# A change to a kernel

A Trainium2 kernel in raw Bass. Each change is traced through the code before it is run; then its result is given, and at the end why.

## The inputs

From the reference program:

~~~python
kernel_name = 'mk_macaron_d4_jaxref_r8_278f67'
~~~

The reference program's inputs, by name, type and shape:

~~~text
L0_attn_x: float32 [1, 2048, 128]
L0_attn_Wq: float32 [128, 1024]
L0_attn_Wk: float32 [128, 256]
L0_attn_Wv: float32 [128, 256]
L0_attn_Wconv: float32 [1536, 4]
L0_attn_Wa: float32 [128, 16]
L0_attn_Walpha: float32 [128, 16]
L0_attn_Wb: float32 [128, 4]
L0_attn_A_log: float32 [16]
L0_attn_dt_bias: float32 [16]
L0_attn_norm_w: float32 [64]
L0_attn_Wo: float32 [1024, 128]
L0_ffn_router_w: float32 [8, 128]
L0_ffn_router_b: float32 [8]
L0_ffn_expert_w: float32 [8, 128, 128]
L0_ffn_expert_b: float32 [8, 128]
L1_attn_W_in: float32 [128, 384]
L1_attn_b_in: float32 [384]
L1_attn_W_out: float32 [128, 128]
L1_attn_b_out: float32 [128]
L1_ffn_rw1: float32 [128, 128]
L1_ffn_rb1: float32 [128]
L1_ffn_rw2: float32 [128, 8]
L1_ffn_rb2: float32 [8]
L1_ffn_we1: float32 [8, 128, 512]
L1_ffn_be1: float32 [8, 512]
L1_ffn_we2: float32 [8, 512, 128]
L1_ffn_be2: float32 [8, 128]
L2_attn_guidance_trajectories: float32 [64, 128]
L2_ffn_router_gate: float32 [8, 128]
L2_ffn_w_gate: float32 [8, 512, 128]
L2_ffn_router_up: float32 [8, 128]
L2_ffn_w_up: float32 [8, 512, 128]
L2_ffn_router_down: float32 [8, 512]
L2_ffn_w_down: float32 [8, 128, 512]
L3_attn_a: float32 [128]
L3_attn_b: float32 [128]
L3_attn_w_out: float32 [128, 128]
L3_attn_b_out: float32 [128]
L3_ffn_router_w: float32 [128, 16]
L3_ffn_wg_r: float32 [16, 128, 32]
L3_ffn_wu_r: float32 [16, 128, 32]
L3_ffn_wd_r: float32 [16, 32, 128]
L3_ffn_wg_s: float32 [2, 128, 64]
L3_ffn_wu_s: float32 [2, 128, 64]
L3_ffn_wd_s: float32 [2, 64, 128]
~~~

## The kernel

This version passes the check below. Parts that the changes do not touch are left out, as marked.

~~~python
import numpy as np
import concourse.bass as bass
from concourse import mybir
from contextlib import ExitStack
F32 = mybir.dt.float32
BF16 = mybir.dt.bfloat16
ACT = mybir.ActivationFunctionType
ALU = mybir.AluOpType
AX = mybir.AxisListType
P = 128
D = 128
T = 2048
TB = 512
NB = T // TB
TPB = TB // P
# ... lines 16 to 20 left out
SLOT_TILES = 2 * TPB + EXPERTS - 1
# ... lines 22 to 25 left out
        self.sem, self.start = sem, LEAD
    def at(self, n):
        return n + (self.start + 1)
class Later:
    def __init__(self, counter, by):
        self.counter, self.by, self.sem = counter, by, counter.sem
    def at(self, n):
        return self.counter.at(n + self.by)
# ... lines 34 to 48 left out
        self.row_pair = [psum[:, b * TB:(b + 2) * TB] for b in (0, 6)]
# ... lines 50 to 74 left out
        self.k, self.xn, self.ring, self.early, self.apart = k, xn, ring, early, apart
        self.bank0, self.bank1, self.ln = k.bank[centre_bank], k.bank[variance_bank], ln
        self.square, self.sd = st("ln_square", [P, TB]), st("ln_sd", [P, P])
        self.centred = Later(k.counter(ln + "_centred"), later)
        self.squared = Later(k.counter(ln + "_squared"), later)
        self.variance = Later(k.counter(ln + "_variance"), later)
        self.deviation = Later(k.counter(ln + "_deviation"), later)
        self.inverted = Later(k.counter(ln + "_inverted"), later)
        self.spread = Later(k.counter(ln + "_spread"), later)
# ... lines 84 to 160 left out
        for i, (router, tokens) in enumerate(layers):
# ... lines 162 to 270 left out
    def act_rows(self, act, n, kept=0):
# ... lines 272 to 393 left out
class LinearDispatch:
# ... lines 395 to 506 left out
        at = (i * TPB + j) * ROUTERS + r
        return bass.IndirectOffsetOnAxis(ap=self.d.row[:, n, at:at + 1], axis=0)
    def pool_scatter(self, pool, n, first=0, end=4 * TPB, when=None):
# ... lines 510 to 512 left out
        for step in range(first, end):
# ... lines 514 to 516 left out
            pool.indirect_dma_start(k.linear_rows[r][n % 2][:, :], self.row(n, r, i, j),
                                            k.desk.tokens[:, n % 2, j, :], None).then_inc(self.put[r][n % 2].sem, 16)
# ... lines 519 to 525 left out
        self.both, self.chosen_slot = (t(n, [P, 2, G, E]) for n in ("both", "chosen_slot"))
# ... lines 527 to 541 left out
        self.both, self.chosen_slot = (t(n, [P, 2, TPB, E]) for n in ("both", "chosen_slot"))
# ... lines 543 to 550 left out
        self.tokens = t("tokens", [P, 2, TPB, D])
class Leftover:
    def __init__(self, k, gather, mix, turn, add, added, passed):
        self.k, self.gather, self.mix, self.turn, self.add, self.added, self.passed = k, gather, mix, turn, add, added, passed
# ... lines 555 to 579 left out
class Ahead:
    def __init__(self, k, st, stage, w, loaded, xn=None, banks=(1,), later=NB, norm_later=NB, centre_bank=0, bank=1, copied_later=0,
# ... lines 582 to 584 left out
        self.kept = self.weights.first_row if self.weights else 0
# ... lines 586 to 588 left out
        self.norm = Norm(k, st, self.xn, variance_bank=banks[0], later=norm_later, early=(stage in ("A1", "L1", "L2")),
                         centre_bank=centre_bank, copied_later=copied_later)
        self.second = Norm(k, st, self.xn, variance_bank=banks[1], later=norm_later, centre_bank=centre_bank if apart is None else apart,
                           early=(stage in ("L1", "L2")), copied_later=copied_later, apart=apart is not None) if len(banks) > 1 else None
# ... lines 593 to 603 left out
    def pe(self, pe, step, n=0):
        if step == "centre":
            self.norm.pe_centre(pe, n)
        elif step == "variance":
            self.norm.pe_variance(pe, n)
        elif step == "spread":
            self.norm.pe_spread(pe, n)
        elif self.route is None:
            return
        elif step == "hidden" and self.stage == "L1":
            pe.wait_ge(self.k.loaded, self.loaded)
            pe.wait_ge(self.norm.normed.sem, self.norm.normed.at(0))
            pe.matmul(self.k.bank[1][:, :], self.w["rw1"], self.xn[:, 0:TB], start=True, stop=True).then_inc(self.r_pre.sem, 1)
        elif step == "tokens":
            self.route.pe_tokens(pe, 0, self.token_bank, self.xn)
        elif step == "logits" and self.stage == "L1":
            pe.wait_ge(self.r_hid.sem, self.r_hid.at(0))
            self.route.pe_logits(pe, self.w["rw2"], lambda j: self.hidden[:, j * P:(j + 1) * P])
        elif step == "logits" and self.stage == "L2":
            pe.wait_ge(self.k.loaded, self.loaded)
            pe.wait_ge(self.norm.normed.sem, self.norm.normed.at(0))
            self.route.pe_logits(pe, self.w["router_gate_up"], lambda j: self.xn[:, j * P:(j + 1) * P])
        elif step == "logits":
            pe.wait_ge(self.k.loaded, self.loaded)
            pe.wait_ge(self.norm.normed.sem, self.norm.normed.at(0))
            self.route.pe_logits(pe, (self.w["router"], lambda j: self.xn[:, j * P:(j + 1) * P]))
        elif step == "by_token":
            self.route.pe_by_token(pe, 0)
        elif step == "turn" and self.stage in ("L1", "L2"):
            self.route.pe_rank(pe, 0)
        elif step == "turn":
            self.route.pe_turn_back(pe, 0)
    def act(self, act, step, n=0):
        if step == "square":
            self.norm.act_square(act, n)
        elif step == "deviation":
            self.norm.act_deviation(act, n)
        elif self.route is None:
            return
        elif step == "hidden" and self.stage == "L1":
            act.wait_ge(self.r_pre.sem, self.r_pre.at(0))
            act.activation(self.hidden[:, :], self.k.bank[1][:, :], ACT.Silu, bias=self.w["rb1"]).then_inc(self.r_hid.sem, 1)
        elif step == "tokens":
            self.route.act_tokens(act, 0, self.token_bank)
        elif step == "logits":
            self.route.act_logits_out(act, 0)
        elif step == "exp":
            self.route.act_exp(act, 0)
        elif step == "rows" and self.stage not in ("L1", "L2"):
            self.route.act_rows(act, 0, self.kept)
# ... lines 654 to 665 left out
    def dve(self, dve, step, n=0):
        if step == "invert":
            self.norm.dve_invert(dve, n)
        elif step == "norm":
            self.norm.dve_norm(dve, n, scale=self.scale)
        elif self.route is None:
            return
        elif step == "choose":
            self.route.dve_choose(dve, 0)
        elif step == "weigh":
            self.route.dve_weigh(dve, 0)
        elif step == "place" and self.stage in ("L1", "L2"):
            self.route.dve_place(dve, 0)
# ... lines 679 to 699 left out
    def dve(self, dve):
        k, left = self.k, self.expert_b
        dve.wait_ge(self.weights_here, 16)
        for part in range(3):
            dve.tensor_copy(k.expert_b_parts[:, part, :], left)
            dve.drain()
            if part < 2:
                dve.tensor_tensor(self.bias_rest[:, :], left, k.expert_b_parts[:, part, :], ALU.subtract)
                dve.drain()
                left = self.bias_rest[:, :]
        dve.tensor_copy(k.ident_bf[:, :], k.ident)
        dve.wait_ge(self.select_here, 16)
        self.cast(dve, "selector8")
        dve.drain()
# ... lines 714 to 742 left out
def load_meanwhile(k, block, loads, then=None):
# ... lines 744 to 752 left out
def top1_ffn(k, w, loads=(), begun=False, follows=None, opening=None):
    nc, E = k.nc, 8
    with ExitStack() as s:
# ... lines 756 to 759 left out
        norm = Norm(k, st, xn, variance_bank=5)
        route = Route(k, st, "route", E, 1, 1, "all", rows, bias=w["router_b"])
        spread, scale, used = (k.counter(x) for x in ("spread", "scaled", "expert_used"))
# ... lines 763 to 768 left out
        ahead = follows(k, st, later=NB, banks=(5,)) if follows else None
# ... lines 770 to 778 left out
        def _(pe):
# ... lines 780 to 800 left out
            def put_weights(m):
# ... lines 802 to 806 left out
                pe.matmul(spread_to[m % 3], k.selector[E][:, e, :], rows[:, n * TB:(n + 1) * TB],
                          start=True, stop=True).then_inc(spread.sem, 1)
# ... lines 809 to 875 left out
        def _(dve):
# ... lines 877 to 886 left out
            def scale_input(m):
                n = m // E
                dve.wait_ge(spread.sem, spread.at(m))
# ... lines 890 to 919 left out
def sorted_silu_ffn(k, w, loads=(), begun=None, follows=None, leave=False):
    nc, C = k.nc, 4
    TILES, RING, LAST, AHEAD = SLOT_TILES, 6, NB * SLOT_TILES - 1, 2
    HIDDEN = (0, 3, 4)
    with ExitStack() as s:
# ... lines 925 to 929 left out
        hidden = st("hidden", [P, len(HIDDEN), C, P])
# ... lines 931 to 933 left out
        norm = Norm(k, st, xn, early=True, centre_bank=5)
# ... lines 935 to 942 left out
        y_kept = [k.counter(f"y_kept_{g}") for g in range(4)]
# ... lines 944 to 947 left out
        ahead = follows(k, st, later=NB, centre_bank=5, copied_later=NB, token_bank=5) if follows else None
        early, linear = ahead and ahead.stage == "A1", ahead and ahead.stage == "L2"
        def dma(counter, n):
            return counter.start + 16 * n
# ... lines 952 to 954 left out
        def gather(pool, n, first=0, end=2 * TPB):
            if first == 0:
                for kept in y_kept:
                    pool.wait_ge(kept.sem, dma(kept, n + 1))
                pool.wait_ge(y_turned.sem, y_turned.at(n - 1))
            for i in range(first, end):
                pool.indirect_dma_start(back_of(n)[:, i // TPB, i % TPB, :], None, k.y_rows[n % 2][:, :],
                                        bass.IndirectOffsetOnAxis(ap=d.row[:, n, i:i + 1], axis=0)).then_inc(y_here.sem, 16)
        def mix(dve, n):
            dve.wait_ge(y_here.sem, dma(y_here, 8 * (n + 1)))
# ... lines 965 to 980 left out
        def _(sp):
# ... lines 982 to 988 left out
            def bring_slots(n, group):
                g, a, b = groups[group]
                if group == 0:
                    sp.wait_ge(put[n % 2].sem, dma(put[n % 2], 8 * (n // 2 + 1)))
# ... lines 993 to 996 left out
            def keep_y(n, group):
                g, a, b = groups[group]
                if n > 1 and group == 0:
                    sp.wait_ge(y_here.sem, dma(y_here, 8 * (n - 1)))
                sp.wait_ge(y_out.sem, y_out.at(n * TILES + b - 1))
                sp.dma_start(k.y_rows[n % 2][a * P:b * P, :].rearrange("(t p) d -> p t d", p=P), y[:, a:b, :]).then_inc(y_kept[g].sem, 16)
# ... lines 1003 to 1014 left out
            for n in range(NB):
                for m in range(TILES):
                    g = n * TILES + m
                    if g + RING <= LAST:
# ... lines 1019 to 1024 left out
                    if n + 1 < NB and m == 9:
                        for group in range(4):
                            bring_slots(n + 1, group)
                    if left and m % 3 == 2:
                        region, array = left.pop(0)
# ... lines 1030 to 1035 stand in the diff
        def _(pool):
            def scatter(n, first, end):
                if n > 1 and first == 0:
                    for here in slots_here:
                        pool.wait_ge(here.sem, dma(here, n - 1))
                route.pool_scatter(pool, n, first, end)
            def reached(n, m):
                pool.wait_ge(pre.sem, pre.at(n * TILES + m + AHEAD))
            if begun.scattered < 2 * TPB:
                route.pool_scatter(pool, 0, begun.scattered)
            for n in range(NB):
                for step in range(2 * TPB if n + 1 < NB else 0):
                    reached(n, 2 + step * 3 // 4)
                    scatter(n + 1, step, step + 1)
                for step in range(2 * TPB if n > 0 else 0):
                    reached(n, 9 + step * 3 // 4 if n + 1 < NB else 2 + step // 2 if linear else 3 + step)
# ... lines 1052 to 1060 stand in the diff
            def turn_tokens(n):
                pe.wait_ge(norm.normed.sem, norm.normed.at(n))
                route.pe_tokens(pe, n, k.bank[5], xn)
            def prepare(n, step):
                if step == "centre":
                    pe.wait_ge(tok_out.sem, tok_out.at(n - 1))
                    norm.pe_centre(pe, n)
                elif step == "variance":
                    pe.wait_ge(route.placed.sem, route.placed.at(n - 1))
                    norm.pe_variance(pe, n)
                elif step == "spread":
                    norm.pe_spread(pe, n)
                elif step == "hidden":
# ... lines 1074 to 1084 left out
            def turn_slots(n, group):
                g, a, b = groups[group]
                pe.wait_ge(slots_here[g].sem, dma(slots_here[g], n + 1))
# ... lines 1088 to 1091 left out
            def first_layer(g):
                n, m = g // TILES, g % TILES
                here = expert_here[g % RING]
                pe.wait_ge(here.sem, dma(here, g // RING + 1))
# ... lines 1096 to 1175 left out
        def _(act):
            def prepare(n, step):
# ... lines 1178 to 1184 left out
                elif step == "tokens":
                    if n > 1:
                        act.wait_ge(put[n % 2].sem, dma(put[n % 2], 8 * (n // 2)))
# ... lines 1188 to 1211 left out
            for n in range(NB):
                for m in range(TILES):
# ... lines 1214 to 1228 left out
                    if linear and n == NB - 1:
                        next_norm(0, {2: "logits", 4: "exp"}.get(m))
                        if m == 2:
                            act.wait_ge(put[0].sem, dma(put[0], 2 * TPB * NB // 2))
# ... lines 1233 to 1237 left out
        def _(dve):
# ... lines 1239 to 1247 left out
            def out_y(g):
                n, m = g // TILES, g % TILES
                dve.wait_ge(y_ready.sem, y_ready.at(g))
                if m % 4 == 0 and n > 0:
                    kept = y_kept[m // 4]
                    dve.wait_ge(kept.sem, dma(kept, n))
# ... lines 1254 to 1315 left out
def sorted_linear_ffn(k, w, loads=(), begun=None, follows=None, left=None):
    nc, C, HALVES, RING = k.nc, 4, 2 * TPB, 6
    TILES = ROUTERS * SLOT_TILES
# ... lines 1319 to 1321 left out
    with ExitStack() as s:
# ... lines 1323 to 1328 left out
        norm = Norm(k, st, xn, early=True, apart=True)
# ... lines 1330 to 1341 left out
        ahead = follows(k, st, later=0, banks=(7, 1), centre_bank=6, bank=7) if follows else None
        def dma(counter, n):
            return counter.start + 16 * n
# ... lines 1345 to 1368 left out
        def _(sp):
# ... lines 1370 to 1377 left out
            def store(n, m):
                i = n * TILES + m
                r, t = divmod(m, SLOT_TILES)
                if m == 0 and n > 1:
                    for j in range(2):
                        sp.wait_ge(gathered[j].sem, dma(gathered[j], 8 * (n - 1)))
# ... lines 1384 to 1405 left out
        def _(pool):
# ... lines 1407 to 1410 left out
            def scatter(n, when):
                if n > 1:
                    for here in slots_here[0] + slots_here[1]:
                        pool.wait_ge(here.sem, dma(here, n - 1))
                route.pool_scatter(pool, n, 0, 4 * TPB, when)
            def gather(n, when):
                step = 0
                for j, r in ((j, r) for j in range(TPB) for r in range(ROUTERS)):
                    if j == 0:
                        for i in range(RING):
                            upto = [t for t in range(SLOT_TILES * (r + 1)) if t % RING == i]
                            pool.wait_ge(stored[i].sem, dma(stored[i], n * TILES // RING + len(upto)))
                    if 4 * n + j > 1:
                        pool.wait_ge(inter_turned.sem, inter_turned.at(4 * n + j - 2))
                    for i in range(2):
                        when(step)
                        step += 1
                        pool.indirect_dma_start(back[:, j % 2, 2 * r + i, :], None, k.linear_y[r][n % 2][:, :],
                                                route.row(n, r, i, j)).then_inc(gathered[j % 2].sem, 16)
# ... lines 1430 to 1442 left out
        def _(pe):
# ... lines 1444 to 1448 left out
            def turn_slots(n, r, g):
                q = group_of(n, r, g)
                pe.wait_ge(slots_here[r][g].sem, dma(slots_here[r][g], n + 1))
# ... lines 1452 to 1617 left out
        def _(act):
# ... lines 1619 to 1623 left out
            def evict(n, m):
                i = n * TILES + m
                act.wait_ge(made.sem, made.at(i))
                if i >= RING:
                    act.wait_ge(stored[i % RING].sem, dma(stored[i % RING], i // RING))
# ... lines 1629 to 1812 left out
def shared_routed_ffn(k, w, loads=(), begun=None, follows=None):
    nc, C = k.nc, 4
    C1 = C + 1
    with ExitStack() as s:
# ... lines 1817 to 1821 left out
        hidden = local("hidden", [P, 2, TB])
        norm = Norm(k, st, xn, variance_bank=7)
# ... lines 1824 to 1832 left out
        ahead = follows(k, st, later=0, banks=(7,)) if follows else None
# ... lines 1834 to 1942 left out
        def _(dve):
            def hide(i):
# ... lines 1945 to 1952 left out
                dve.tensor_tensor(hidden[:, i % 2, :], gates, up_to[i % 2], ALU.mult).then_inc(inter_ready.sem, 1)
# ... lines 1954 to 1988 left out
        norm = Norm(k, st, driven, variance_bank=5)
# ... lines 1990 to 1992 left out
        ahead = follows(k, st, later=0, banks=(7, 7), centre_bank=3)
# ... lines 1994 to 2065 left out
def window_attention(k, w, follows=None):
    nc, G, NT = k.nc, 64, T // P
    V = P + G
    with ExitStack() as s:
# ... lines 2070 to 2091 left out
        ahead = follows(k, junk_st, later=0, norm_later=0, banks=(7, 7), centre_bank=6, bank=7, token_bank=6)
# ... lines 2093 to 2095 left out
        def two_banks(b, at=0):
# ... lines 2097 to 2102 left out
        def _(pe):
            def centre(b):
# ... lines 2105 to 2109 left out
            def project(b):
                if b == 0:
                    pe.wait_ge(guide_ready.sem, guide_ready.at(0))
                pe.wait_ge(deviation.sem, deviation.at(b))
# ... lines 2114 to 2137 left out
            def turn(b):
# ... lines 2139 to 2191 left out
        def _(act):
# ... lines 2193 to 2195 left out
            def deviate(b):
# ... lines 2197 to 2201 left out
                act.activation(of(rstd, b), of(var, b), ACT.Sqrt, scale=1.0 / D, bias=k.ln_eps[:, :]).then_inc(deviation.sem, 1)
# ... lines 2203 to 2251 left out
        def _(dve):
# ... lines 2253 to 2264 left out
            def normalise(b):
                dve.wait_ge(deviation.sem, deviation.at(b))
# ... lines 2267 to 2334 left out
            ahead.dve(dve, "choose")
            add_to_x(3)
            ahead.dve(dve, "weigh")
            ahead.dve(dve, "place")
# ... lines 2339 to 2342 left out
def softmax_attention(k, w, scratch, follows=None, left=None):
    nc = k.nc
    HEADS, HD, GH = 16, 8, 4
    GROUPS, KT, QB = HEADS // GH, T // P, NB
    STEPS = GROUPS * QB
# ... lines 2348 to 2355 stand in the diff
               27: ("v", 3, 0)}
    ITEMS = [("row", 0, 0), ("row", 0, 1), ("qk", 0, 0), ("qk", 0, 1), *ITEM_AT.values()]
    SPREAD_AT, MIX_AT, ADD_AT, INVERT_AT, NORM_AT = 13, 3, 6, 11, 14
    ROW_ITEMS = [(n, j) for kind, n, j in ITEMS if kind == "row"]
# ... lines 2360 to 2364 left out
    with ExitStack() as s:
        st = lambda name, shape, dt=F32: s.enter_context(nc.sbuf_tensor(k.fresh(name), shape, dt))
        xn = k.xn[:, :]
        q_ops = k.big_low[:, 0:8192].bitcast(BF16).rearrange("p (b q h t) -> p b q h t", b=2, q=QB, h=GH)
# ... lines 2369 to 2371 left out
        k_ops = st("k_ops", [P, 2, GH, T], BF16)
        row_k = [k.big_tail[:, b * (T // 2):(b + 1) * (T // 2)].bitcast(BF16) for b in range(2)]
        row_q = [k.first[:, b * (T // 2):(b + 1) * (T // 2)].bitcast(BF16) for b in range(2)]
        v_all = [t[:, :].bitcast(F32).rearrange("p (t c) -> p t c", c=P) for t in (k.rows, k.down_rows)]
        row_of = ((row_k[0], 0), (row_q[0], 1))
        early = Carve(k.probs[:, :])
# ... lines 2378 to 2384 stand in the diff
        highest = low("highest", [P, 2, GH * TPB, 4])
        neg_max = low("neg_max", [P, GH * TPB])
        max_rest = low("max_rest", [P, GH * TPB])
        max_parts = low("max_parts", [P, P], BF16)
# ... lines 2389 to 2392 left out
        row_high.append(low("row_high_1", [P, TB], BF16))
        row_high.append(k.big_mid[:, T + TB:T + TB + TB // 2].bitcast(BF16))
        row_whole = [sums[:, 0, :], sums[:, 1, :], k.big_mid[:, T:T + TB]]
        names = ("qk_pre", "qk_out", "qk_split", "v_pre", "v_out", "v_ready",
                 "max_loaded", "row_scores", "row_max", "max_split", "max_turned", "max_out", "scores", "exponentials",
# ... lines 2398 to 2400 left out
        (pre, out, split, v_pre, v_out, v_ready, max_loaded, row_scores, row_max, max_split,
         max_turned, max_out, scores, expd, summed, sums_out, sums_dealt, inverted, inverse_back, normalised, y_ready,
         x_done, ones_made, inverse_kept, neg_made, row_pre, row_out, row_made, queries_loaded, packed) = (k.counter(x) for x in names)
        kept, loaded, rows_loaded = ([k.counter(f"{x}_{b}") for b in range(2)] for x in ("qk_kept", "operands_loaded", "rows_loaded"))
        def dma(counter, n):
            return n * 16 + counter.start
        def pair_at(m):
            i, hp = m // PAIRS_OF, m % 2
            return (i, hp, m // 2 % 4, m // 8) if i == 0 else (i, hp, m % PAIRS_OF // 8, m // 2 % 4)
        def pairs_before(i, kt):
            if i == 0:
                return BEGUN + 2 * kt + sum(1 for at in MORE_AT if at < kt)
            return min(AHEAD + PAIRS_OF * i + 2 * kt, PAIRS_OF * STEPS)
        def last_pair_before(i, kt):
# ... lines 2415 to 2421 stand in the diff
        TURN_SLOT = GH * (TURN_AT + 1)
        def ring_at(i, m):
            return i * RING_OF + m + (1 if m >= TURN_SLOT and i + 1 < STEPS else 0)
        def ring_bank(at):
            return k.bank[2 + at % 3]
        def wait_ring(eng, at):
# ... lines 2428 to 2431 left out
            if slot == TURN_SLOT and i + 1 < STEPS:
                eng.wait_ge(max_out.sem, max_out.at(i + 1))
            else:
                eng.wait_ge(expd.sem, expd.at(i * TILES_OF + slot - (1 if slot > TURN_SLOT and i + 1 < STEPS else 0)))
        ahead = follows(k, Carve(k.big_low[:, 0:8 * TB]), later=0, banks=(1, 6), apart=6, token_bank=0, copied_later=NB) if follows else None
# ... lines 2437 to 2442 left out
        with nc.Block() as block:
            @block.sync
            def _(sp):
                def store_parts(n, j):
                    sp.wait_ge(split.sem, split.at(2 * n + j))
                    for part in range(3):
                        src = parts[:, n % 2, j, part, :]
                        if j == 0:
                            sp.dma_start(q_parts[part, :, n, :, :].rearrange("d h t -> h d t"), src).then_inc(kept[n % 2].sem, 16)
                            if part < 2:
                                sp.dma_start(row_parts[part, :, :, n * TB:(n + 1) * TB].rearrange("d h t -> h d t"),
                                             src).then_inc(kept[n % 2].sem, 16)
                        else:
                            sp.dma_start(k_parts[part, :, :, n * TB:(n + 1) * TB].rearrange("d h t -> h d t"),
                                         src).then_inc(kept[n % 2].sem, 16)
                def load_row_keys(g):
                    if g > 1:
                        sp.wait_ge(row_scores.sem, row_scores.at(PAIRS_OF * (g - 1) * QB - 1))
# ... lines 2461 to 2465 left out
                def load_operands(g, parts):
                    if g == 1 and 0 in parts:
                        sp.wait_ge(ones_made.sem, ones_made.at(1))
                    if g > 1:
                        sp.wait_ge(scores.sem, scores.at(TILES_OF * (g - 1) * QB - 1))
# ... lines 2471 to 2478 left out
                def load_first_keys(n):
                    sp.wait_ge(kept[n % 2].sem, dma(kept[n % 2], (n // 2 + 1) * STORES))
# ... lines 2481 to 2492 left out
                def put_max(i):
                    sp.wait_ge(max_out.sem, max_out.at(i))
                    if i > 0:
                        sp.wait_ge(max_loaded.sem, dma(max_loaded, i))
                    sp.dma_start(q_ops[M_ROW:M_ROW + 3, i // QB % 2, i % QB, :, :].rearrange("p h t -> p (h t)"),
                                 max_rows[:, :]).then_inc(max_loaded.sem, 16)
                def deal_sums(i):
                    sp.wait_ge(sums_out.sem, sums_out.at(i))
                    if i > 0:
                        sp.wait_ge(inverse_back.sem, dma(inverse_back, GH * i))
                    sp.dma_start(inverse[:, :], sums[HD:P:32, i % 2, :]).then_inc(sums_dealt.sem, 16)
                def spread_inverse(i):
# ... lines 2505 to 2508 left out
                    sp.wait_ge(inverse_kept.sem, dma(inverse_kept, i + 1))
# ... lines 2510 to 2541 left out
            def _(pool):
# ... lines 2543 to 2551 left out
                def split_max(i):
                    n = GH * TPB
                    pool.wait_ge(neg_made.sem, neg_made.at(i))
                    pool.wait_ge(max_turned.sem, max_turned.at(i - 1))
                    left = neg_max[:, :]
                    for part in range(3):
                        pool.tensor_copy(max_parts[:, part * n:(part + 1) * n], left)
                        pool.drain()
                        if part < 2:
                            pool.tensor_tensor(max_rest[:, :], left, max_parts[:, part * n:(part + 1) * n], ALU.subtract)
                            pool.drain()
                            left = max_rest[:, :]
                    pool.drain().then_inc(max_split.sem, 1)
                def values(g):
                    if g > 1:
                        pool.wait_ge(summed.sem, summed.at((g - 1) * QB * KT - 1))
# ... lines 2568 to 2573 left out
                    last.then_inc(v_ready.sem, 1)
                def normalise(i):
                    pool.wait_ge(inverse_back.sem, dma(inverse_back, GH * (i + 1)))
                    pool.tensor_tensor(sums[:, i % 2, :], sums[:, i % 2, :], by_sum[:, :], ALU.mult).then_inc(normalised.sem, 1)
                def fill_operands(b):
# ... lines 2579 to 2585 stand in the diff
                pool.drain().then_inc(ones_made.sem, 1)
                for n in range(NB):
                    for j in range(2):
                        split_operand(n, j)
                pool.memset(v_group[1], 0.0)
                pool.wait_ge(v_pre.sem, v_pre.at(NB - 1))
                pool.memset(v_group[0], 0.0)
                pool.drain()
                for g in range(2):
# ... lines 2595 to 2602 stand in the diff
                for i in range(STEPS):
                    if i % QB == 0 and i > 0 and i // QB + 1 < GROUPS:
                        values(i // QB + 1)
                    if i > 0:
                        normalise(i - 1)
                    if i + 1 < STEPS:
                        split_max(i + 1)
# ... lines 2610 to 2612 left out
            def _(pe):
                def item(kind, n, j):
                    at = ITEMS.index((kind, n, j))
                    if at > 3:
                        was, of, part = ITEMS[at - 4]
                        if was == "row":
                            pe.wait_ge(row_out.sem, row_out.at(ROW_ITEMS.index((of, part))))
# ... lines 2620 to 2641 left out
                    tokens = xn[:, n * TB:(n + 1) * TB]
                    if kind == "row":
                        pe.matmul(into[:, :], w["row_q" if j else "row_k"], tokens, start=True, stop=True).then_inc(row_pre.sem, 1)
                    elif kind == "qk":
                        pe.matmul(into[:, :], w["qk"][:, j, :], tokens, start=True, stop=True).then_inc(pre.sem, 1)
# ... lines 2647 to 2649 left out
                                           start=True, stop=True)
                        mm.then_inc(v_pre.sem, 1)
                def row_pair(m):
                    i, hp, qt, kb = pair_at(m)
# ... lines 2654 to 2661 stand in the diff
                        pe.wait_ge(row_max.sem, row_max.at(m - 2))
                    for h in (2 * hp, 2 * hp + 1):
                        rows = slice(32 * h, 32 * h + 32)
                        at = i % QB * TB + qt * P
                        mm = pe.matmul(k.row_pair[hp][:, (h % 2) * TB:(h % 2 + 1) * TB], row_q[g % 2][rows, at:at + P],
                                       row_k[g % 2][rows, kb * TB:(kb + 1) * TB], start=True, stop=True)
                    mm.then_inc(row_scores.sem, 1)
                def turn_max(i):
                    pe.wait_ge(max_split.sem, max_split.at(i))
                    if i == 0:
                        pe.wait_ge(row_max.sem, row_max.at(PAIRS_OF - 1))
# ... lines 2673 to 2679 left out
                def score(i, m):
                    g, kt, h = i // QB, m // GH, m % GH
                    if m == 0:
                        if i == 0:
                            pe.wait_ge(loaded[0].sem, dma(loaded[0], FIRST_OPERANDS))
                        elif i == 1:
                            pe.wait_ge(queries_loaded.sem, dma(queries_loaded, 9))
                        elif i % QB == 0:
                            pe.wait_ge(loaded[g % 2].sem, dma(loaded[g % 2], OPERANDS * ((g + 1) // 2) + (FIRST_OPERANDS if g == 2 else 0)))
                        pe.wait_ge(max_loaded.sem, dma(max_loaded, i + 1))
                    wait_ring(pe, ring_at(i, m))
                    pe.matmul(ring_bank(ring_at(i, m))[:, :], k_ops[:, g % 2, h, kt * P:(kt + 1) * P],
                              q_ops[:, g % 2, i % QB, h, :], start=True, stop=True).then_inc(scores.sem, 1)
                def sum_values(i, kt):
                    g = i // QB
                    pe.wait_ge(expd.sem, expd.at(i * TILES_OF + (kt * GH + GH - 1)))
# ... lines 2696 to 2702 left out
                def turn_last():
                    pe.wait_ge(sums_out.sem, sums_out.at(STEPS - 1))
# ... lines 2705 to 2707 left out
                    pe.wait_ge(inverted.sem, inverted.at(STEPS - 1))
# ... lines 2709 to 2711 left out
                def project(i, before):
                    qb = i % QB
                    pe.wait_ge(packed.sem, dma(packed, GH * (i + 1)))
# ... lines 2715 to 2717 left out
                def project_last():
                    others = (GROUPS - 1) * GH * HD
                    pe.wait_ge(packed.sem, dma(packed, GH * (STEPS - 1)))
                    pe.wait_ge(x_done.sem, x_done.at(QB - 2))
                    pe.matmul(k.bank[7][:, :], w["out"][0:others, 0:D], attn[0:others, (QB - 1) * TB:T], start=True, stop=False)
                    turn_last()
                    pe.wait_ge(sums_out.sem, sums_out.at(STEPS))
                    pe.matmul(k.bank[7][:, :], w["out"][:, D:2 * D], sums[:, LAST, :], start=False, stop=True).then_inc(y_ready.sem, 1)
# ... lines 2726 to 2741 stand in the diff
                for m in range(PAIRS_OF):
                    row_pair(m)
                    if m in ITEM_AT:
                        item(*ITEM_AT[m])
# ... lines 2746 to 2748 left out
                for m in range(PAIRS_OF, BEGUN):
                    if m == PAIRS_OF + 1:
                        pe.wait_ge(max_out.sem, max_out.at(0))
                    row_pair(m)
                for i in range(STEPS):
                    for m in range(TILES_OF):
                        kt, h = m // GH, m % GH
# ... lines 2756 to 2761 stand in the diff
                                row_pair(pair - 1)
                            if i > 0 or kt > 0:
                                sum_values(i if kt > 0 else i - 1, (kt - 1) % KT)
                        if h < GH - 1:
                            continue
                        if ahead:
# ... lines 2768 to 2773 stand in the diff
                            project(i - 1, last_pair_before(i, kt))
                        elif more:
                            for later in range(pair + 1, pair_end):
                                row_pair(later)
                sum_values(STEPS - 1, KT - 1)
                project_last()
            @block.scalar
            def _(act):
                def item(kind, n, j):
                    made = item_bank(kind, n, j)
                    if kind == "centre":
                        norm.act_square(act, n)
                    elif kind == "variance":
                        norm.act_deviation(act, n)
                    elif kind == "row":
                        at = ROW_ITEMS.index((n, j))
                        act.wait_ge(row_pre.sem, row_pre.at(at))
                        act.wait_ge(row_made.sem, row_made.at(at - 3))
                        bias = w["row_bias"][:, j:j + 1]
                        act.activation(row_whole[at % 3], made[:, :], ACT.Identity, bias=bias)
                        act.activation(row_high[at % 3][:, :], made[:, :], ACT.Identity, bias=bias).then_inc(row_out.sem, 1)
                    elif kind == "qk":
# ... lines 2796 to 2798 left out
                        if n > 1:
                            act.wait_ge(kept[n % 2].sem, dma(kept[n % 2], STORES * (n // 2)))
# ... lines 2801 to 2806 left out
                def max_rows_out(i):
                    act.wait_ge(max_turned.sem, max_turned.at(i))
                    if i > 0:
                        act.wait_ge(max_loaded.sem, dma(max_loaded, i))
# ... lines 2811 to 2813 left out
                def exponential(i, m):
                    kt, h = m // GH, m % GH
                    act.wait_ge(scores.sem, scores.at(i * TILES_OF + m))
                    if h == 0 and (i > 0 or kt > 1):
                        act.wait_ge(summed.sem, summed.at(i * KT + kt - 2))
                    act.activation(probs[:, kt % 2, h, :], ring_bank(ring_at(i, m))[:, :], ACT.Exp, scale=SCALE).then_inc(expd.sem, 1)
                def copy_sums(i):
                    act.wait_ge(summed.sem, summed.at(i * KT + (KT - 1)))
                    if i > 0:
                        act.wait_ge(packed.sem, dma(packed, GH * i))
# ... lines 2824 to 2827 left out
                for i in range(STEPS):
                    for m in range(TILES_OF):
                        exponential(i, m)
                        if m == 2 and i > 0:
                            copy_sums(i - 1)
                        if m == TURN_AT * GH + 3 and i + 1 < STEPS:
# ... lines 2834 to 2840 stand in the diff
                                ahead.second.act_deviation(act, 1)
                copy_sums(STEPS - 1)
                act.wait_ge(max_turned.sem, max_turned.at(STEPS + 1))
                act.activation(sums[:, LAST, :], k.bank[3][:, :], ACT.Copy).then_inc(sums_out.sem, 1)
            @block.vector
            def _(dve):
                def row_operand(n, j):
                    rows, less = row_of[j]
                    at = ROW_ITEMS.index((n, j))
                    dve.wait_ge(row_out.sem, row_out.at(at))
                    dve.scalar_tensor_tensor(rows[:, n * TB:(n + 1) * TB], row_high[at % 3][:, :], w["row_less"][:, less:less + 1],
                                             row_whole[at % 3], ALU.mult, ALU.add).then_inc(row_made.sem, 1)
                def row_highest(m):
# ... lines 2854 to 2856 left out
                    dve.tensor_reduce(into, k.row_pair[hp].rearrange("p (h t) -> p h t", h=2), AX.X, ALU.max).then_inc(row_max.sem, 1)
                    if m % PAIRS_OF == PAIRS_OF - 1:
                        dve.drain()
                        dve.wait_ge(max_split.sem, max_split.at(i - 1))
                        dve.tensor_reduce(neg_max[:, :], highest[:, i % 2, :, :], AX.X, ALU.max,
                                          negate=True).then_inc(neg_made.sem, 1)
                def invert(i):
                    dve.wait_ge(sums_dealt.sem, dma(sums_dealt, i + 1))
                    dve.reciprocal(inverse[:, :], inverse[:, :]).then_inc(inverted.sem, 1)
                def divide_last():
                    dve.wait_ge(max_turned.sem, max_turned.at(STEPS))
                    by_token = k.bank[2][:, :].rearrange("p (a m) -> p a m", m=32)
# ... lines 2869 to 2876 left out
                row_operand(0, 0)
                row_operand(0, 1)
                for m in range(BEGUN):
# ... lines 2880 to 2884 left out
                    elif m == INVERT_AT:
                        norm.dve_invert(dve, NB - 1)
                    elif m == NORM_AT:
                        norm.dve_norm(dve, NB - 1)
# ... lines 2889 to 2909 stand in the diff
                        for later in range(pair + 1, pair_end):
                            row_highest(later)
                divide_last()
                add_to_x(QB - 1)
    for name, n in (*((f"qk_kept_{b}", NB // 2 * STORES) for b in range(2)),
                    ("queries_loaded", 9), ("operands_loaded_0", FIRST_OPERANDS + OPERANDS), ("operands_loaded_1", GROUPS // 2 * OPERANDS),
                    ("rows_loaded_0", ROW_OPERANDS), ("rows_loaded_1", GROUPS // 2 * ROW_OPERANDS), ("max_loaded", STEPS), ("sums_dealt", STEPS - 1), ("inverse_kept", STEPS - 1), ("inverse_back", GH * (STEPS - 1)),
                    ("sums_packed", GH * (STEPS - 1))):
# ... lines 2918 to 2932 left out
class GateTables:
# ... lines 2934 to 2944 left out
        self.kept = [k.counter(f"gka_kept_{b}") for b in range(4)]
# ... lines 2946 to 2951 left out
    def wait_tiles(self, eng):
        for kept in self.kept:
            eng.wait_ge(kept.sem, kept.start + 16 * NB * 12 // 4)
# ... lines 2955 to 2973 left out
        act.activation(tmp, tmp, ACT.Ln, bias=self.w["one"]).then_inc(self.act_step.sem, 1)
# ... lines 2975 to 3063 left out
def project_and_convolve(k, w, scratch, gates, tiles):
    nc = k.nc
    TILES, KTILE = 12, 8
    st = Carve(k.big_high[:, 0:TAPS_AT])
    ring = [st(f"xn{b}", [P, 3 + TB]) for b in range(2)]
    norm = Norm(k, st, None, ring=[xn[:, 3:] for xn in ring])
# ... lines 3070 to 3080 left out
    kept = [k.counter(f"gka_kept_{b}") for b in range(4)]
# ... lines 3082 to 3088 left out
    with nc.Block() as block:
# ... lines 3090 to 3134 left out
        def _(act):
# ... lines 3136 to 3145 left out
            def finish(n, j):
# ... lines 3147 to 3152 left out
                act.wait_ge(kept[j % 4].sem, n * (16 * TILES // 4) + (16 * (j // 4) + kept[j % 4].start))
# ... lines 3154 to 3238 left out
        def _(sp):
            for n in range(NB):
                for j in range(TILES):
                    if n == NB - 1 and j == 8:
                        gates.sp_keep(sp, 0)
                    elif n == NB - 1 and j == 9:
# ... lines 3245 to 3247 left out
                        for b in range(4):
                            sp.wait_ge(kept[b].sem, 16 * (NB - 1) * TILES // 4 + kept[b].start)
                        tiles.load_qkv(sp, 0, 0)
                    sp.wait_ge(silu.sem, silu.at(n * TILES + j))
                    sp.dma_start(scratch[bass.ts(n, TPB), :, j, :].rearrange("c p t -> p c t"),
                                 out[:, j % 4, :].rearrange("p (c t) -> p c t", t=CH)).then_inc(kept[j % 4].sem, 16)
# ... lines 3254 to 3258 left out
def run_chunks(k, w, tables, tiles, follows):
# ... lines 3260 to 3275 left out
    def all_of(dma, c, n=1):
# ... lines 3277 to 3285 left out
    with ExitStack() as s:
        local = lambda name, shape, dt=F32: s.enter_context(nc.sbuf_tensor(k.fresh(name), shape, dt))
        ahead = follows(k, local, later=0, norm_later=0, banks=(7, 1), centre_bank=6, bank=4)
        ahead.second.bank0 = k.bank[0]
# ... lines 3290 to 3446 left out
        def _(act):
# ... lines 3448 to 3475 left out
            def deviation(c):
# ... lines 3477 to 3560 left out
        def _(dve):
# ... lines 3562 to 3603 left out
            def variance(c):
# ... lines 3605 to 3741 left out
            "before": np.triu(np.full((P, P), 1 / P, f), 1), "tile_no": np.tile(np.arange(16, dtype=f)[None], (P, 1)),
# ... lines 3743 to 3822 left out
    where, at = {}, 0
# ... lines 3824 to 3844 left out
def build(nc, dram, where, x_in, x_out, stages=STAGES):
    with ExitStack() as stack:
# ... lines 3847 to 3852 left out
        resident.update(A0=first[:, 0:width["A0"]], L3=first[:, 0:width["L3"]],
                        A3=first[:, width["L3"]:width["L3"] + width["A3"]],
                        A1=second[:, 0:width["A1"]], A2=second[:, 0:width["A2"]])
# ... lines 3856 to 3870 left out
        k.big_mid = big[:, 16768:21504]
# ... lines 3872 to 3874 left out
        k.centre, k.mean, k.ident, k.ln_eps, k.before, k.tile_no = (
            piece("const", n) for n in ("centre", "mean", "ident", "ln_eps", "before", "tile_no"))
# ... lines 3877 to 3902 left out
        k.loaded = stack.enter_context(nc.semaphore("loaded"))
# ... lines 3904 to 4011 left out
~~~

## The check

Each version is built for the chip and then run in the instruction-level simulator with its race detector on. The run must end, and the outputs must be finite and agree with the reference within bounds. A version can fail by a data race, a semaphore race, a deadlock, NaN or inf, wrong values, a read of memory that it has not written, or a refusal by the build. The simulator fills memory that was never written with NaN and refuses most reads of bytes that still belong to an earlier tile. The race detector takes semaphore waits and drains, with what follows from them, as order. Queue order serves between TensorE's matmuls and transposes, except in the row-tile case below; on another engine it does not order a compute instruction's write after an earlier compute instruction's read, whatever the distance. It also counts as data races, when nothing orders them, two engines on one PSUM bank and 32-partition quadrant, reads included; two matmuls from different row tiles of one tiling mode into one bank and quadrant; and two Pool instructions in which different Q7 cores both read or both write the same 16 partitions, the cores being counted from each operand's start partition. A wait on an engine's compute instruction covers its earlier compute instructions. Most reads of SBUF or PSUM bytes last written under another tensor's name are refused, padding included.

## Change 1, to the kernel above

~~~diff
--- before.py
+++ after.py
@@ -1030,6 +1030,9 @@
                         sp.dma_start(region, array).then_inc(k.loaded, 16)
                 keep_y(n, 3)
             assert not left
+            if leave and early:
+                for kept in y_kept:
+                    sp.wait_ge(kept.sem, dma(kept, NB))
             if loads:
                 sp.wait_ge(k.loaded, 16 * k.loads)
         @block.gpsimd
@@ -1052,9 +1055,7 @@
                     gather(pool, n - 1, step, step + 1)
             if linear:
                 ahead.pool(pool, 9, lambda step: reached(NB - 1, 7 + step // 2 - AHEAD))
-            if early:
-                gather(pool, NB - 1, 0, 3 if leave else 2 * TPB)
-            elif not leave:
+            if not leave:
                 gather(pool, NB - 1)
         @block.tensor
         def _(pe):
@@ -2348,8 +2349,8 @@
     SCALE = HD ** -0.5
     TILES_OF = KT * GH
     PAIRS_OF = 2 * GH * TPB
-    AHEAD = PAIRS_OF + 8
-    BEGUN, MORE_AT = PAIRS_OF + 3, (1, 4, 7, 10, 12)
+    AHEAD = PAIRS_OF + 6
+    BEGUN, MORE_AT = PAIRS_OF + 3, (4, 8, 12)
     ITEM_AT = {0: ("row", 1, 0), 1: ("v", 0, 0), 3: ("v", 1, 0), 5: ("left", 3, 0), 7: ("centre", 3, 0), 9: ("variance", 3, 0),
                10: ("qk", 1, 0), 11: ("row", 2, 0), 12: ("qk", 1, 1), 15: ("qk", 2, 0), 17: ("row", 3, 0), 18: ("qk", 2, 1),
                20: ("qk", 3, 0), 21: ("v", 2, 0), 22: ("row", 1, 1), 23: ("qk", 3, 1), 24: ("row", 2, 1), 26: ("row", 3, 1),
@@ -2378,7 +2379,7 @@
         bank_at = lambda *of: 2 + ITEMS.index(of) % 4
         norm = Norm(k, early, xn, early=True, centre_bank=bank_at("centre", NB - 1, 0), variance_bank=bank_at("variance", NB - 1, 0))
         parts = early("qk_parts", [P, 2, 2, 3, TB], BF16)
-        row_high = [early("row_high_0", [P, TB], BF16)]
+        row_high = [k.big_mid[:, T + 3 * TB // 2:T + 2 * TB].bitcast(BF16)]
         whole = k.big_low[:, 8192:8192 + 4 * TB].rearrange("p (a t) -> p a t", a=4)
         probs = k.probs[:, :].rearrange("p (b h t) -> p b h t", b=2, h=GH)
         low = Carve(k.big_low[:, 8192 + group_cols:12500])
@@ -2415,7 +2416,7 @@
             return pairs_before(i, kt) - 1
         def item_bank(kind, n, j):
             return k.bank[bank_at(kind, n, j)]
-        TURN_AT, PROJECT_AT, LAST = 13, 10, (STEPS - 1) % 2
+        TURN_AT, PROJECT_AT, LAST = 14, 11, (STEPS - 1) % 2
         FIRST_PROJECTED = STEPS - QB
         attn = k.big_mid[:, 0:T]
         RING_OF = TILES_OF + 1
@@ -2579,7 +2580,7 @@
                     pool.memset(k_ops[64:P, b, :, :].bitcast(F32), BF16_ONES)
                     pool.memset(k.big_low[64:P, b * 4096:(b + 1) * 4096], 0.0)
                     pool.drain()
-                left.gather(pool, 3, 2 * TPB)
+                left.gather(pool, 0, 2 * TPB)
                 fill_operands(0)
                 pool.memset(max_parts[:, :], 0.0)
                 pool.memset(by_sum[:, :], 1.0)
@@ -2595,8 +2596,9 @@
                     pool.memset(v_group[g][:, :, :, HD:HD + 1], 1.0)
                 pool.drain()
                 pool.wait_ge(v_out.sem, v_out.at(NB - 1))
+                split_max(0)
                 values(0)
-                split_max(0)
+                pool.drain()
                 fill_operands(1)
                 pool.drain().then_inc(ones_made.sem, 1)
                 values(1)
@@ -2654,8 +2656,8 @@
                     g = i // QB
                     if m < PAIRS_OF and m % 8 == 0:
                         pe.wait_ge(row_made.sem, row_made.at(max(ROW_ITEMS.index((kb, 0)), 1)))
-                    elif m == PAIRS_OF:
-                        pe.wait_ge(row_made.sem, row_made.at(2 * NB - 1))
+                    elif m % PAIRS_OF == 0 and m < PAIRS_OF * QB:
+                        pe.wait_ge(row_made.sem, row_made.at(ROW_ITEMS.index((m // PAIRS_OF, 1))))
                     elif m % (PAIRS_OF * QB) == 0:
                         pe.wait_ge(rows_loaded[g % 2].sem, dma(rows_loaded[g % 2], ROW_OPERANDS * ((g + 1) // 2)))
                     if m > 1:
@@ -2726,16 +2728,16 @@
                 def host(t):
                     if t == 13:
                         pe.wait_ge(row_max.sem, row_max.at(PAIRS_OF * STEPS - 1))
-                    elif t == 20:
+                    elif t == 21:
                         pe.wait_ge(ahead.norm.normed.sem, ahead.norm.normed.at(0))
-                    ahead.pe(pe, {13: "centre", 15: "variance", 18: "spread", 20: "tokens", 21: "hidden", 23: "logits", 24: "by_token",
-                                  26: "turn"}.get(t))
+                    ahead.pe(pe, {13: "centre", 15: "variance", 19: "spread", 21: "tokens", 22: "hidden", 24: "logits", 25: "by_token",
+                                  27: "turn"}.get(t))
                     if t == 14:
                         ahead.second.pe_centre(pe, 1)
                     elif t == 15:
                         pe.wait_ge(ahead.norm.copied.sem, ahead.norm.copied.at(1))
                         ahead.second.pe_variance(pe, 1)
-                    elif t == 19:
+                    elif t == 20:
                         ahead.second.pe_spread(pe, 1)
                 for of in ITEMS[0:4]:
                     item(*of)
@@ -2756,6 +2758,8 @@
                         score(i, m)
                         pair, pair_end = pairs_before(i, kt), pairs_before(i, kt + 1)
                         more = pair < PAIRS_OF * STEPS
+                        if h == 0 and pair_end - pair > 2:
+                            row_pair(pair)
                         if h == 2:
                             if kt == PROJECT_AT + 1 and more and i > FIRST_PROJECTED:
                                 pe.wait_ge(x_done.sem, x_done.at(i - 1 - FIRST_PROJECTED))
@@ -2768,6 +2772,8 @@
                             host((i - STEPS + 2) * KT + kt)
                         if kt == TURN_AT and i + 1 < STEPS:
                             turn_max(i + 1)
+                        if pair_end - pair > 2:
+                            pair += 1
                         if more:
                             row_pair(pair)
                         if kt == PROJECT_AT and i > FIRST_PROJECTED:
@@ -2834,7 +2840,7 @@
                             max_rows_out(i + 1)
                         if ahead and m % GH == GH - 1:
                             t = (i - STEPS + 2) * KT + m // GH
-                            ahead.act(act, {13: "square", 16: "deviation", 21: "tokens", 22: "hidden", 23: "logits", 25: "exp"}.get(t))
+                            ahead.act(act, {13: "square", 16: "deviation", 22: "tokens", 23: "hidden", 24: "logits", 26: "exp"}.get(t))
                             if t == 14:
                                 ahead.second.act_square(act, 1)
                             elif t == 16:
@@ -2889,21 +2895,23 @@
                     if m in KEYS_AT:
                         row_operand(KEYS_AT[m], 0)
                     if m == PAIRS_OF - 1:
-                        for n in range(1, NB):
-                            row_operand(n, 1)
+                        dve.wait_ge(max_split.sem, max_split.at(0))
+                        row_operand(1, 1)
                 for i in range(STEPS):
                     for kt in range(KT):
                         pair, pair_end = pairs_before(i, kt), pairs_before(i, kt + 1)
-                        if kt == 4 and i > 0:
+                        if kt == 6 and i > 0:
                             invert(i - 1)
+                        if i == 0 and kt in (2, 6):
+                            row_operand(2 if kt == 2 else 3, 1)
                         if pair < PAIRS_OF * STEPS:
                             row_highest(pair)
                         if ahead:
                             t = (i - STEPS + 2) * KT + kt
-                            ahead.dve(dve, {17: "invert", 18: "norm", 24: "choose", 26: "weigh", 27: "place"}.get(t))
+                            ahead.dve(dve, {17: "invert", 19: "norm", 25: "choose", 27: "weigh", 28: "place"}.get(t))
                             if t == 17:
                                 ahead.second.dve_invert(dve, 1)
-                            elif t == 19:
+                            elif t == 20:
                                 ahead.second.dve_norm(dve, 1)
                         if kt == PROJECT_AT and i > FIRST_PROJECTED:
                             add_to_x(i - 1 - FIRST_PROJECTED)
~~~

### Trace

1. Hunks in order.
- sorted_silu_ffn: SP waits on the four `y_kept` when `leave and early`. The Pool tail gather runs only when not `leave`.
- Constants: `AHEAD` 40 to 38, `MORE_AT` to (4, 8, 12).
- `row_high[0]` moves from the probs carve to `big_mid[T+768:T+1024]`.
- `TURN_AT` 14, `PROJECT_AT` 11.
- Pool: gather from 0; `split_max(0)` before `values(0)`, plus a drain.
- PE: `row_pair` waits on one row operand per 32 pairs; `host` shifts; the first of three pairs moves to h == 0.
- ACT and DVE hosts shift; `row_operand(2,1)` and `(3,1)` move into step 0; `invert` goes to kt 6.

2. Gather. Do steps 0 to 2 lose their waits? With `first == 0`, `gather` waits each `y_kept` at start + 64 and `y_turned.at(NB-2)`. Those waits now run on Pool in the attention block, assuming `left.gather` forwards its arguments; its body is left out. The destination is the same buffer that steps 3 to 7 already filled there, and `mix` waits for all 8, so that buffer was already kept live. The new SP wait asks for 16*NB, which four `keep_y` calls per group supply. For early without `leave`, the default `end=2 * TPB` gives the old gather.

3. Pair counts. PAIRS_OF = 32, KT = 16. `pairs_before(0,16)` = 35+32+3 = 70 and `pairs_before(1,0)` = 38+32 = 70, so no gap. Step 0: kt 3 gives 41,42; kt 4 gives 43,44,45; kt 8 gives 52..54; kt 12 gives 61..63; kt 13 starts at 64. PE at kt 4 issues 43 at h 0. At h 3 `pair += 1` makes 44 and the later range gives 45. DVE runs 43, 44, 45. Pair 43 waits for `row_max.at(41)`, which DVE makes at kt 3. Middle step i=7: three pairs never occur, so h 0 adds nothing. Step 14: 486+2kt, so the last pairs 510,511 fall at kt 12; kt 13 has `more` false.

4. Does turn_max come after its maximum? Pair 32(i+2)-1 is at kt 12 in every step (38+24 = 62, 63), and in step 0 also. `turn_max` is at kt 14. TURN_SLOT = 60; score m=59 has slot 59, the turn has 60, m=60 has 61. ACT calls `max_rows_out` at m = 14*4+3 = 59, the same place. The ring wait for slot 63 meets `max_out.at(i+1)`, issued before exponential 60. No cycle there.

5. Row operand waits. ROW_ITEMS: (1,1)=5, (2,1)=6, (3,1)=7. DVE makes 5 after m=31, 6 at kt 2, 7 at kt 6, in index order. PE waits `row_made.at(5)` at pair 32, at(6) at 64, at(7) at 96; pair 128 falls through to `rows_loaded` since `m < PAIRS_OF * QB` fails. Pairs 64..95 read columns 2*TB on, exactly what 6 wrote. Columns written at kt 2 and 6 are disjoint from the TB..2TB being read.

6. New DVE wait on `max_split.at(0)` before pair 32: a cycle? Pool's `split_max(0)` needs `neg_made.at(0)`, issued by `row_highest(31)` just before, and `v_out.at(NB-1)`. The last v item is at m=27. ACT's row items wait `row_made.at(at-3)`, at most 4 for item 7, and DVE has made that before m=31 if `KEYS_AT` does. `values(0)` now follows, and is first needed by `sum_values(0,0)` at kt 1. No loop.

7. What did the old PE wait on `row_made.at(7)` cover? It ordered the row sources against later overwriters.
- `row_high[0]` was in probs, which step 0's exponentials write while item 6 is still unread until kt 2. The move to `big_mid` takes it out of that reach.
- `row_whole[0]` is `sums[:,0]`, read by item 6. `copy_sums(0)` writes it after `summed.at(15)`, which PE issues in step 1, after pair 64 waited on `row_made.at(6)`. Ordered.
- `row_whole[1]`, item 7: `copy_sums(1)` waits for summed of step 1, after pair 96 (70+26, kt 13). Ordered.
- `row_high[1]` is in the `low` carve, apart from probs.

8. PSUM banks of items row(2,1) and row(3,1), bank 2..5: are they drained before the first scores write them? Pool waits `v_out.at(NB-1)` before `split_max(0)`. If ACT issues `v_out`, it covers its earlier reads, and PE waits `max_split`. That line remains ahead of `split_max(0)` after the swap. PE also waits `max_out.at(0)` at m=33.

9. New address. `row_whole[2]` is T..T+512, `row_high[2]` T+512..T+768, new T+768..T+1024: 256 fp32 columns, 512 bf16. `attn` ends at T; `big_mid` is 4736 wide and 3072 is used. Other tenants of that stretch may stand in left-out lines; the printed ones do not touch it. Start partition is 0 for every input of `scalar_tensor_tensor`, so no quadrant mismatch arises.

10. Pool neighbours. `split_max(0)` ends in a drain, then `values(0)`, then the new drain, then `fill_operands(1)`. The Trainium skill's GPSIMD page warns that consecutive Pool instructions are no barrier between Q7 cores; the added drain answers that where the old `split_max` drain stood.

11. project at kt 11. i=14: pair 508 is issued, then project with before=507, read by DVE at kt 10. At kt 12, h 2 waits `x_done.at(1)`, then pairs 509, 510, 511. DVE: 508, `add_to_x(1)`, 509, then 510, 511. `second.pe_centre(1)` at t 14 comes after `x_done.at(1)`, and t 13 waits `row_max.at(511)`. i=15: project at t 27, `add_to_x(2)` at DVE t 27, and `project_last` waits `x_done.at(2)`.

12. Host chain. ACT deviation 16, DVE invert 17, PE spread 19, DVE norm 19, second spread and norm 20, PE tokens 21 after normed, ACT tokens 22, PE hidden 22, ACT hidden 23, PE logits 24, ACT logits 24, PE by_token 25, DVE choose 25, ACT exp 26, PE turn 27, DVE weigh 27, place 28. From the spreads on, each moved one slot together, so producer-before-consumer order is kept. Bank 1 for hidden is reached only after `normed.at(0)`. `invert(14)` at t 22 lies between norm 20 and choose 25; its input comes from `copy_sums(14)` at m 2, and its result feeds project at t 27.

13. Weighing. No printed line yields a failure. The riskiest new access is the deferred read of `row_high[0]` and `sums[:,0]` at step 0, kt 2; `row_made.at(6)` waited at pair 64, ahead of `summed.at(15)`, closes the latter, and the new address closes the former. The residual doubt is an unseen tenant of `big_mid[T+768:T+1024]`. The forecast is a pass.

Verdict before the run: it passes the check (chance of passing: 82 in 100).

### Result

The version passed the check. It also gave the right result on a Trainium2 chip.

## Why change 1 passed

A near version failed with a data race:

~~~text
RaceCondition: Serialization hazard (Pool instruction with Q7 core 4 writing SBUF partitions 64-79 then Pool instruction with Q7 core 0 writing SBUF partitions 64-79): the earlier instruction is Pool instruction #381 and engine Pool is only synchronized with Pool instructions through #379 when the current instruction issues; two Q7 cores both reading, or both writing, the same 16 SBUF partitions at the same time can corrupt data and hang the Pool engine (seen on trn2 hardware). Make the Pool engine wait for the earlier instruction's completion before it issues the current one.
Earlier instruction:
[cut]
~~~

From that version to this one:

~~~diff
--- before.py
+++ after.py
@@ -2599,4 +2599,5 @@
                 split_max(0)
                 values(0)
+                pool.drain()
                 fill_operands(1)
                 pool.drain().then_inc(ones_made.sem, 1)
~~~

The fragile place is the swap on Pool. In the before version the order was `values(0)`, `split_max(0)`, `fill_operands(1)`. Every `split_max` contains drains and ends in `pool.drain().then_inc(max_split.sem, 1)`, so `values(0)` was finished before the fills began. With `split_max(0)` moved first, `values(0)` stands directly before `fill_operands(1)`, whose memsets start at partition 64: `pool.memset(k_ops[64:P, b, :, :].bitcast(F32), BF16_ONES)`.

The Q7 cores are counted from the operand's start partition. In the fill, core 0 therefore writes partitions 64-79. In an instruction starting at partition 0, core 4 writes them. The near version's message names exactly this pair: core 4, then core 0, both writing 64-79, with Pool synchronized only through #379 when #381 is the earlier instruction. The body of `values` is not printed and the message shows no source lines, but the lines that differ place #381: `split_max(0)` ends in a drain, and the only added line is a drain right after `values(0)`, so the earlier instruction must stand between the two, in `values(0)`.

The one differing line, `pool.drain()` after `values(0)`, orders the two. The rule comes from the check and the message; the GPSIMD page's statement that consecutive Pool instructions are no barrier between cores supports it. The two need not touch the same tensor. This version passed in the simulator and on the chip.

The trace in hindsight. The forecast was right. Step 10 holds the deciding line: it sees that the added drain takes over from the drain ending `split_max(0)`. It cites only the general warning and never derives the clash, core 4 from start 0 against core 0 from start 64, both on 64-79; step 13 then ranks another access as riskiest. The pair counts, `row_made` indices, slot 60 and the host times recount correctly. Left-out lines carry part of step 2 (the body of `left.gather`), step 7 (where `row_high_0` lay in the carve), step 8 (who raises `v_out`) and step 9 (other tenants of `big_mid`). The pass settles these doubts for this version as the check sees them.

To carry over. When Pool work is reordered, check each new pair of neighbours whose operands start at different partitions for two Q7 cores on the same 16 partitions, and see whether the moved block carried the drain that kept them apart.
